# Completion semaphores for the query/key part stores in the QKV projection, and the waits on them in the projection and attention phases

A Trainium2 kernel in raw Bass, reviewed for correctness before it was run.

## The reference

~~~python
import numpy as np
import jax
import jax.numpy as jnp
def _softmax(x, axis=-1):
    return jax.nn.softmax(x, axis=axis)
def _gelu(x):
    return jax.nn.gelu(x, approximate=True)
def _silu(x):
    return jax.nn.silu(x)
def _sigmoid(x):
    return jax.nn.sigmoid(x)
def _layernorm(x, axis=-1, eps=1e-05):
    m = jnp.mean(x, axis=axis, keepdims=True)
    v = jnp.var(x, axis=axis, keepdims=True)
    return (x - m) / jnp.sqrt(v + eps)
def _scatter_add(tgt, idx, src, axis=0):
    return tgt.at[idx].add(src)
def _segment_sum(src, seg, n):
    return jax.ops.segment_sum(src, seg, n)
kernel_name = 'mk_flamingo_gated_d2_seqx_r4_af06a6'
def setup_inputs(seed: int=0):
    np.random.seed(seed)
    _w = jnp.asarray
    def _rec_inputs():
        import jax
        import jax.numpy as jnp
        _rk = jax.random.key(seed)
        x = -0.0003929 + 0.9999 * jax.random.normal(jax.random.fold_in(_rk, 1), (2, 1024, 256), jnp.float32)
        _lenS = 1024 - jax.random.randint(jax.random.fold_in(_rk, 7), (2,), 0, max(1, 1024 // 4) + 1, jnp.int32)
        _lenS2 = 77 - jax.random.randint(jax.random.fold_in(_rk, 8), (2,), 0, max(1, 77 // 4) + 1, jnp.int32)
        _ctx_2048P = jax.random.normal(jax.random.fold_in(_rk, 11), (2, 16, 512), jnp.float32)
        _ctx_2048c = jax.random.dirichlet(jax.random.fold_in(_rk, 511), 0.3 * jnp.ones((16,), jnp.float32), (2, 77))
        _ctx_2048t = jnp.einsum('bsk,bkd->bsd', _ctx_2048c, _ctx_2048P)
        _ctx_2048t = _ctx_2048t * jax.lax.rsqrt(jnp.mean(jnp.square(_ctx_2048t)) + 1e-12) * 0.953939
        ctx_2048 = 4.13588e-05 + 0.999923 * (_ctx_2048t + 0.3 * jax.random.normal(jax.random.fold_in(_rk, 611), (2, 77, 512), jnp.float32))
        _validS = jnp.arange(1024)[None, :] < _lenS[:, None]
        _validS2 = jnp.arange(77)[None, :] < _lenS2[:, None]
        _causal = jnp.tril(jnp.ones((1024, 1024), dtype=bool))
        mask_BxS2_if0 = jnp.where(jnp.ones((2, 77), dtype=bool), 4, 0).astype(jnp.int32)
        _g = jax.random.normal(jax.random.fold_in(_rk, 9001), (2, 2), jnp.float32)
        _g = jnp.sign(_g) * jnp.maximum(jnp.abs(_g), 1.0) + (_g == 0) * 1.0
        g_xattn = _g[0]
        g_ffn = _g[1]
        return (x, ctx_2048, mask_BxS2_if0, g_xattn, g_ffn)
    x, ctx_2048, mask_BxS2_if0, g_xattn, g_ffn = _rec_inputs()
    def _L0_xattn_setup():
        import jax, jax.numpy as jnp
        import numpy as np
        B, L, P = (4, 1024, 256)
        D_MODEL = 256
        D_GLOBAL = 512
        HEADDIM = 32
        EPSILON = 0.001
        RMS_EPS = 1e-05
        def rmsnorm(x, g, eps=RMS_EPS):
            var = jnp.mean(jnp.square(x), axis=-1, keepdims=True)
            return x * jax.lax.rsqrt(var + eps) * g
        def _hnet_depool(h, h_patch_full, patch_lens):
            h_patch = h_patch_full[..., :D_MODEL]
            bsz, plen = (h_patch.shape[0], h_patch.shape[1])
            seqlen = h.shape[1]
            logp = jnp.full((bsz, plen), -EPSILON, dtype=jnp.float32)
            bidx = jnp.cumsum(patch_lens, axis=1) - 1
            boundary_mask = jnp.zeros((bsz, seqlen), dtype=jnp.int32)
            boundary_mask = boundary_mask.at[jnp.arange(bsz)[:, None], bidx].set(1)
            dt = (-jnp.log(-jnp.expm1(logp))).astype(h_patch.dtype)
            x = h_patch / dt[..., None]
            n_heads = D_MODEL // HEADDIM
            A = -jnp.ones((n_heads,), dtype=jnp.float32)
            bcoef = jnp.exp(logp).astype(h_patch.dtype)
            x4 = x.reshape(bsz, plen, n_heads, HEADDIM)
            a = jnp.exp(dt[:, :, None] * A[None, None, :])
            u = (dt * bcoef)[:, :, None, None] * x4
            a_b = jnp.broadcast_to(a[..., None], u.shape)
            def comb(lft, rgt):
                aL, uL = lft
                aR, uR = rgt
                return (aL * aR, uL * aR + uR)
            _, s = jax.lax.associative_scan(comb, (a_b, u), axis=1)
            depool = s.reshape(bsz, plen, D_MODEL)
            plug = jnp.clip(jnp.cumsum(boundary_mask, axis=1) - 1, 0, plen - 1)
            depool_out = depool[jnp.arange(bsz)[:, None], plug]
            return depool_out + h
        key = jax.random.key(seed)
        k1, k2, k3, k4 = jax.random.split(key, 4)
        embeds = jax.random.normal(k1, (B, L, D_MODEL), dtype=jnp.float32)
        patch_embeds = jax.random.normal(k2, (B, P, D_GLOBAL), dtype=jnp.float32)
        patch_lens = jnp.full((B, P), L // P, dtype=jnp.int64)
        W_in = jax.random.normal(k3, (D_MODEL, D_MODEL), dtype=jnp.float32) * 0.02
        b_in = jnp.zeros((D_MODEL,), dtype=jnp.float32)
        g_res = jnp.ones((D_MODEL,), dtype=jnp.float32)
        g_init = jnp.ones((D_GLOBAL,), dtype=jnp.float32)
        return {'embeds': embeds, 'patch_embeds': patch_embeds, 'patch_lens': patch_lens, 'W_in': W_in, 'b_in': b_in, 'g_res': g_res, 'g_init': g_init}
    _L0_xattn_all = _L0_xattn_setup()
    _L0_xattn_in = {k: v for k, v in _L0_xattn_all.items() if k in ('W_in', 'b_in', 'g_res', 'g_init')}
    del _L0_xattn_all
    def _L0_ffn_setup():
        import jax, jax.numpy as jnp
        import numpy as np
        NEG_INF = jnp.float32(-1000000000.0)
        def _router(x, Wr, br, top_k=2):
            logits = jnp.einsum('bsd,de->bse', x, Wr) + br
            _, top_idx = jax.lax.top_k(logits, top_k)
            num_experts = logits.shape[-1]
            mask = jnp.any(top_idx[..., None] == jnp.arange(num_experts), axis=-2)
            sparse_logits = jnp.where(mask, logits, NEG_INF)
            weights = jax.nn.softmax(sparse_logits, axis=-1)
            return (weights, top_idx, mask)
        key = jax.random.key(seed)
        ks = jax.random.split(key, 8)
        B, S, D, E, H = (4, 512, 256, 8, 1024)
        sd = 1.0 / np.sqrt(D)
        sh = 1.0 / np.sqrt(H)
        x = jax.random.normal(ks[0], (B, S, D), dtype=jnp.float32)
        Wr = jax.random.normal(ks[1], (D, E), dtype=jnp.float32) * sd
        br = jnp.zeros((E,), dtype=jnp.float32)
        W1 = jax.random.normal(ks[2], (E, D, H), dtype=jnp.float32) * sd
        b1 = jnp.zeros((E, H), dtype=jnp.float32)
        W2 = jax.random.normal(ks[3], (E, H, D), dtype=jnp.float32) * sh
        b2 = jnp.zeros((E, D), dtype=jnp.float32)
        return {'x': x, 'Wr': Wr, 'br': br, 'W1': W1, 'b1': b1, 'W2': W2, 'b2': b2}
    _L0_ffn_all = _L0_ffn_setup()
    _L0_ffn_in = {k: v for k, v in _L0_ffn_all.items() if k in ('Wr', 'br', 'W1', 'b1', 'W2', 'b2')}
    del _L0_ffn_all
    def _L1_xattn_setup():
        import jax, jax.numpy as jnp
        import numpy as np
        NUM_HEADS = 16
        key = jax.random.key(seed)
        ks = jax.random.split(key, 5)
        dim = 256
        B, N, N_c = (4, 256, 64)
        x = jax.random.normal(ks[0], (B, N, dim), dtype=jnp.float32)
        context = jax.random.normal(ks[1], (B, N_c, 2 * dim), dtype=jnp.float32)
        w_qkv = jax.random.normal(ks[2], (3 * dim, dim), dtype=jnp.float32) * 0.02
        w_proj = jax.random.normal(ks[3], (dim, dim), dtype=jnp.float32) * 0.02
        b_proj = jax.random.normal(ks[4], (dim,), dtype=jnp.float32) * 0.02
        return {'x': x, 'context': context, 'w_qkv': w_qkv, 'w_proj': w_proj, 'b_proj': b_proj}
    _L1_xattn_all = _L1_xattn_setup()
    _L1_xattn_in = {k: v for k, v in _L1_xattn_all.items() if k in ('w_qkv', 'w_proj', 'b_proj')}
    del _L1_xattn_all
    def _L1_ffn_setup():
        import jax, jax.numpy as jnp
        import numpy as np
        E = 32
        K = 4
        H = 256
        I = 192
        ROUTED_SCALING_FACTOR = 1.0
        key = jax.random.key(seed)
        k0, k1, k2, k3, k4, k5 = jax.random.split(key, 6)
        return {'hidden_states': jax.random.normal(k0, (1, 512, H), jnp.float32), 'gate_w': jax.random.normal(k1, (E, H), jnp.float32) * 0.02, 'w1': jax.random.normal(k2, (E, H, I), jnp.float32) * 0.02, 'w3': jax.random.normal(k3, (E, H, I), jnp.float32) * 0.02, 'w2': jax.random.normal(k4, (E, I, H), jnp.float32) * 0.02, 'e_bias': jax.random.normal(k5, (E,), jnp.float32) * 0.02}
    _L1_ffn_all = _L1_ffn_setup()
    _L1_ffn_in = {k: v for k, v in _L1_ffn_all.items() if k in ('gate_w', 'w1', 'w3', 'w2', 'e_bias')}
    del _L1_ffn_all
    return {'x': x, 'ctx_2048': ctx_2048, 'mask_BxS2_if0': mask_BxS2_if0, 'g_xattn': g_xattn, 'g_ffn': g_ffn, 'L0_xattn_W_in': _L0_xattn_in['W_in'], 'L0_xattn_b_in': _L0_xattn_in['b_in'], 'L0_xattn_g_res': _L0_xattn_in['g_res'], 'L0_xattn_g_init': _L0_xattn_in['g_init'], 'L0_ffn_Wr': _L0_ffn_in['Wr'], 'L0_ffn_br': _L0_ffn_in['br'], 'L0_ffn_W1': _L0_ffn_in['W1'], 'L0_ffn_b1': _L0_ffn_in['b1'], 'L0_ffn_W2': _L0_ffn_in['W2'], 'L0_ffn_b2': _L0_ffn_in['b2'], 'L1_xattn_w_qkv': _L1_xattn_in['w_qkv'], 'L1_xattn_w_proj': _L1_xattn_in['w_proj'], 'L1_xattn_b_proj': _L1_xattn_in['b_proj'], 'L1_ffn_gate_w': _L1_ffn_in['gate_w'], 'L1_ffn_w1': _L1_ffn_in['w1'], 'L1_ffn_w3': _L1_ffn_in['w3'], 'L1_ffn_w2': _L1_ffn_in['w2'], 'L1_ffn_e_bias': _L1_ffn_in['e_bias']}
def reference(x, ctx_2048, mask_BxS2_if0, g_xattn, g_ffn, L0_xattn_W_in, L0_xattn_b_in, L0_xattn_g_res, L0_xattn_g_init, L0_ffn_Wr, L0_ffn_br, L0_ffn_W1, L0_ffn_b1, L0_ffn_W2, L0_ffn_b2, L1_xattn_w_qkv, L1_xattn_w_proj, L1_xattn_b_proj, L1_ffn_gate_w, L1_ffn_w1, L1_ffn_w3, L1_ffn_w2, L1_ffn_e_bias):
    import jax
    import jax.numpy as jnp
    def _L0_xattn_ref(embeds, patch_embeds, patch_lens, W_in, b_in, g_res, g_init):
        import jax, jax.numpy as jnp
        import numpy as np
        B, L, P = (4, 1024, 256)
        D_MODEL = 256
        D_GLOBAL = 512
        HEADDIM = 32
        EPSILON = 0.001
        RMS_EPS = 1e-05
        def rmsnorm(x, g, eps=RMS_EPS):
            var = jnp.mean(jnp.square(x), axis=-1, keepdims=True)
            return x * jax.lax.rsqrt(var + eps) * g
        def _hnet_depool(h, h_patch_full, patch_lens):
            h_patch = h_patch_full[..., :D_MODEL]
            bsz, plen = (h_patch.shape[0], h_patch.shape[1])
            seqlen = h.shape[1]
            logp = jnp.full((bsz, plen), -EPSILON, dtype=jnp.float32)
            bidx = jnp.cumsum(patch_lens, axis=1) - 1
            boundary_mask = jnp.zeros((bsz, seqlen), dtype=jnp.int32)
            boundary_mask = boundary_mask.at[jnp.arange(bsz)[:, None], bidx].set(1)
            dt = (-jnp.log(-jnp.expm1(logp))).astype(h_patch.dtype)
            x = h_patch / dt[..., None]
            n_heads = D_MODEL // HEADDIM
            A = -jnp.ones((n_heads,), dtype=jnp.float32)
            bcoef = jnp.exp(logp).astype(h_patch.dtype)
            x4 = x.reshape(bsz, plen, n_heads, HEADDIM)
            a = jnp.exp(dt[:, :, None] * A[None, None, :])
            u = (dt * bcoef)[:, :, None, None] * x4
            a_b = jnp.broadcast_to(a[..., None], u.shape)
            def comb(lft, rgt):
                aL, uL = lft
                aR, uR = rgt
                return (aL * aR, uL * aR + uR)
            _, s = jax.lax.associative_scan(comb, (a_b, u), axis=1)
            depool = s.reshape(bsz, plen, D_MODEL)
            plug = jnp.clip(jnp.cumsum(boundary_mask, axis=1) - 1, 0, plen - 1)
            depool_out = depool[jnp.arange(bsz)[:, None], plug]
            return depool_out + h
        h = rmsnorm(embeds, g_res)
        h = jnp.einsum('bld,ed->ble', h, W_in) + b_in
        h_patch = rmsnorm(patch_embeds, g_init)
        return _hnet_depool(h, h_patch, patch_lens)
    def _L0_ffn_ref(x, Wr, br, W1, b1, W2, b2):
        import jax, jax.numpy as jnp
        import numpy as np
        NEG_INF = jnp.float32(-1000000000.0)
        def _router(x, Wr, br, top_k=2):
            logits = jnp.einsum('bsd,de->bse', x, Wr) + br
            _, top_idx = jax.lax.top_k(logits, top_k)
            num_experts = logits.shape[-1]
            mask = jnp.any(top_idx[..., None] == jnp.arange(num_experts), axis=-2)
            sparse_logits = jnp.where(mask, logits, NEG_INF)
            weights = jax.nn.softmax(sparse_logits, axis=-1)
            return (weights, top_idx, mask)
        weights, top_idx, mask = _router(x, Wr, br, top_k=2)
        num_experts = W1.shape[0]
        out = jnp.zeros_like(x)
        for e in range(num_experts):
            h = jax.nn.relu(jnp.einsum('bsd,dh->bsh', x, W1[e]) + b1[e])
            y = jnp.einsum('bsh,hd->bsd', h, W2[e]) + b2[e]
            w = weights[:, :, e] * mask[:, :, e].astype(x.dtype)
            out = out + y * w[:, :, None]
        return out
    def _L1_xattn_ref(x, context, w_qkv, w_proj, b_proj):
        import jax, jax.numpy as jnp
        import numpy as np
        NUM_HEADS = 16
        B, N, C = x.shape
        H = NUM_HEADS
        D = C // H
        scale = D ** (-0.5)
        qkv = (x @ w_qkv.T).reshape(B, N, 3, H, D).transpose(2, 0, 3, 1, 4)
        q, k, v = (qkv[0], qkv[1], qkv[2])
        N_c = context.shape[1]
        kv = context.reshape(B, N_c, 2, H, D).transpose(2, 0, 3, 1, 4)
        extra_k, extra_v = (kv[0], kv[1])
        k = jnp.concatenate([extra_k, k], axis=2)
        v = jnp.concatenate([extra_v, v], axis=2)
        dtype = q.dtype
        attn = jnp.einsum('bhnd,bhmd->bhnm', q * scale, k).astype(jnp.float32)
        attn = jax.nn.softmax(attn, axis=-1).astype(dtype)
        out = jnp.einsum('bhnm,bhmd->bhnd', attn, v)
        out = out.transpose(0, 2, 1, 3).reshape(B, N, C)
        return out @ w_proj.T + b_proj
    def _L1_ffn_ref(hidden_states, gate_w, w1, w3, w2, e_bias):
        import jax, jax.numpy as jnp
        import numpy as np
        E = 32
        K = 4
        H = 256
        I = 192
        ROUTED_SCALING_FACTOR = 1.0
        orig_shape = hidden_states.shape
        x = hidden_states.reshape(-1, orig_shape[-1])
        T = x.shape[0]
        router_logits = x @ gate_w.T
        scores = jax.nn.sigmoid(router_logits.astype(jnp.float32))
        _, topk_ids = jax.lax.top_k(scores + e_bias[None, :], K)
        topk_w = jnp.take_along_axis(scores, topk_ids, axis=1)
        topk_w = topk_w / jnp.sum(topk_w, axis=1, keepdims=True)
        combine = jnp.zeros((T, E), jnp.float32).at[jnp.arange(T)[:, None], topk_ids].add(topk_w)
        g = jnp.einsum('th,ehi->tei', x, w1)
        u = jnp.einsum('th,ehi->tei', x, w3)
        a = jax.nn.silu(g) * u * combine[:, :, None].astype(x.dtype)
        out = jnp.einsum('tei,eih->th', a, w2)
        out = out * ROUTED_SCALING_FACTOR
        return out.reshape(orig_shape)
    x = x + jnp.tanh(g_xattn[0]) * _L0_xattn_ref(_layernorm(x, axis=-1), ctx_2048, mask_BxS2_if0, L0_xattn_W_in, L0_xattn_b_in, L0_xattn_g_res, L0_xattn_g_init)
    x = x + jnp.tanh(g_ffn[0]) * _L0_ffn_ref(_layernorm(x, axis=-1), L0_ffn_Wr, L0_ffn_br, L0_ffn_W1, L0_ffn_b1, L0_ffn_W2, L0_ffn_b2)
    x = x + jnp.tanh(g_xattn[1]) * _L1_xattn_ref(_layernorm(x, axis=-1), ctx_2048, L1_xattn_w_qkv, L1_xattn_w_proj, L1_xattn_b_proj)
    x = x + jnp.tanh(g_ffn[1]) * _L1_ffn_ref(_layernorm(x, axis=-1), L1_ffn_gate_w, L1_ffn_w1, L1_ffn_w3, L1_ffn_w2, L1_ffn_e_bias)
    return x
_drawn_inputs = setup_inputs
def setup_inputs(seed=0):
    import zlib
    import numpy as np
    out = dict(_drawn_inputs(seed))
    spreads = {'g_ffn': (-1.0, 0.6),
     'L0_xattn_b_in': (0.0, 0.1),
     'L0_xattn_g_res': (1.0, 0.2),
     'L0_xattn_g_init': (1.0, 0.2),
     'L0_ffn_br': (0.0, 0.1),
     'L0_ffn_b1': (0.0, 0.27),
     'L0_ffn_b2': (0.0, 0.1)}
    factors = {'L1_xattn_b_proj': 4.247,
     'L1_ffn_gate_w': 8.0,
     'L1_ffn_w1': 8.0,
     'L1_ffn_w3': 8.0,
     'L1_ffn_w2': 8.0,
     'L1_ffn_e_bias': 8.0}
    for name, (base, spread) in spreads.items():
        noise = np.random.default_rng([zlib.crc32(name.encode()), seed]).standard_normal(out[name].shape)
        drawn = base * np.exp(spread * noise) if base else spread * noise
        out[name] = jnp.asarray(drawn.astype(out[name].dtype))
    for name, factor in factors.items():
        out[name] = (out[name] * factor).astype(out[name].dtype)
    return out
~~~

## The kernel before

This version failed with a semaphore race:

~~~text
SemaphoreRace: Activation (I-4523) waits for semaphore $118 qkv_stored0 >= 16, which can be met by SP (I-4201) (incremented it to 16) and also by SP (I-4209) (incremented it to 32): on hardware the wait may pass after either.
~~~

Parts that the change does not touch are left out, as marked.

~~~python
from contextlib import ExitStack, contextmanager
import numpy as np
import concourse.bass as bass
from concourse import mybir
F32 = mybir.dt.float32
BF16 = mybir.dt.bfloat16
F16 = mybir.dt.float16
U32 = mybir.dt.uint32
I32 = mybir.dt.int32
ALU = mybir.AluOpType
ACT = mybir.ActivationFunctionType
AX = mybir.AxisListType
P = 128
B, S, D = 2, 1024, 256
DK = D // P
NTOK = B * S
NTILE = NTOK // P
TPB = S // P
CL, CD = 77, 512
HB = 512
E0, K0, H0 = 8, 2, 1024
HK0 = H0 // P
E1, K1, I1 = 32, 4, 192
IH = I1 // 2
NT0 = (NTOK * K0 - E0) // P + E0
NT1 = (NTOK * K1 - E1) // P + E1
RING0, RING1 = 3, 4
HEADS, HD = 16, D // 16
GH = 4
NGRP = B * HEADS // GH
KEYS = CL + S
MT = 1 + TPB
QB = (0, 0, 1, 1, 0, 2)
KB = (0, 1, 0, 1, 2, 0)
XCH = 4
CNTB, DEPB = 4, 3
QROWS = len(QB) * HD
AROWS = QROWS + 3
LN_EPS = 1e-5
RMS_EPS = 1e-5
PATCH_EPS = 1e-3
# ... lines 42 to 45 left out
ARENA = W2_1 + E1 * 2 * D * 4
LOGITS_AT = 3 * 4 * D * 4
TOP = ARENA - (DK * D + D + DK * E1) * 4
W2_TOP = (TOP - W2_1) // (2 * D * 4)
EARLY = 26
# ... lines 51 to 53 left out
class Chain:
    def __init__(self, eng, sem, carrier=None):
        self.eng, self.sem, self.base, self.k, self.it, self.per, self.carrier = eng, sem, 0, 0, None, 0, carrier
    def __call__(self, ins):
        self.k += 1
        ins.then_inc(self.sem, 1)
        at = self.base + self.k
        self.eng.wait_ge(self.sem, at if self.it is None else self.it * self.per + at)
        if self.carrier is not None:
            self.eng.sem_inc(self.carrier, 1)
    @contextmanager
    def turns(self, it, per, times):
# ... lines 66 to 68 left out
        self.base, self.k, self.it = self.base + per * times, 0, None
def tile_loop(eng, n, ring, body):
    for j in range(ring + 1):
        body(j, j % ring, j // ring, j == 0, False)
    turns = (n - 2 - ring) // ring
    with eng.Fori(1, 1 + turns) as t:
        for u in range(ring):
            body(t * ring + (1 + u), (1 + u) % ring, t + (1 + u) // ring, False, False)
    for j in range(1 + ring + turns * ring, n):
        body(j, j % ring, j // ring, False, j == n - 1)
def skewed(eng, turns, ahead, behind):
    ahead(0)
    with eng.Fori(0, turns - 1) as t:
        ahead(t + 1)
        behind(t)
# ... lines 84 to 94 left out
def make_env(nc, ctx, a, out):
    e = Memory()
    e.nc, e.a, e.out = nc, a, out
    def sb(name, shape, dt=F32):
        return ctx.enter_context(nc.sbuf_tensor(name, shape, dt))
    e.used = []
    def new_semaphore(name):
        e.used.append(nc.alloc_semaphore(name=name))
        return e.used[-1]
    e.sem = new_semaphore
    e.w0_in, e.w13_early, e.w13_in, e.w2_in = (ctx.enter_context(nc.semaphore(n)) for n in ("w0_in", "w13_early", "w13_in", "w2_in"))
# ... lines 106 to 135 left out
    e.ps = ctx.enter_context(nc.psum_tensor("ps", [P, 8, HB], F32))
    def dram(name, shape, dt=F32):
        return nc.dram_tensor(name, shape, dt, kind="Internal").ap()
    e.xn = [dram("xn0", [NTOK, D]), dram("xn1", [NTOK, D])]
    e.y = [dram("y0", [NTOK * K0 + P, D]), dram("y1", [NT1 * P, D])]
    e.qp = dram("q_parts", [3, D, NTOK], BF16)
    e.kp = dram("k_parts", [3, D, B, KEYS], BF16)
    def carve(off, shape, dt=F32, base=e.arena):
        n = int(np.prod(shape))
# ... lines 145 to 170 left out
    e.dep = carve(o, [B, D]); o += B * D * 4
    e.plug = carve(o, [NTOK], BF16); o += NTOK * 2
    e.winT = carve(o, [DK, D]); o += DK * D * 4
    e.free1 = o
# ... lines 175 to 179 left out
def prepare(e):
# ... lines 181 to 206 left out
    BC = B * CL
# ... lines 208 to 213 left out
    NTR, BIB, TRB = 3, CNTB, 0
    N_CTX, N_WIN, N_SMALL = 3, 4, 8
    wrap = ps[0:CL, BIB + 1, 0:BC + B]
    same = ps[0:CL, TRB, 0:BC].rearrange("p (b q) -> p b q", b=B)
    TURNS_BEFORE_ROOT = (4, 4)
# ... lines 219 to 222 left out
    MIXER_TURNS = len(turn)
# ... lines 224 to 226 left out
    QKV_TURNS = len(turn)
# ... lines 228 to 236 left out
    with nc.Block() as block:
        @block.sync
        def _(sp):
            def load(dst, src, loaded):
                sp.dma_start(dst, src, allow_slow_non_contiguous=True).then_inc(loaded, 16)
            load(lens_i, a["mask_BxS2_if0"].rearrange("b s -> s b"), ctx_in)
            load(e.ctx, a["ctx_2048"].rearrange("b s d -> s b d"), ctx_in)
            load(ginit, a["L0_xattn_g_init"][0:D].partition_broadcast(CL), ctx_in)
            x = a["x"].rearrange("b (t p) d -> p (b t) d", p=P)
            for c in range(XCH):
                tiles = slice(c * NTILE // XCH, (c + 1) * NTILE // XCH)
                load(e.x[:, tiles], x[:, tiles], x_in[c])
            for dst, src in (
                (win, a["L0_xattn_W_in"].rearrange("(k p) d -> p k d", p=P)),
                (gres, a["L0_xattn_g_res"].rearrange("(k p) -> p k", p=P)),
                (e.bin[0:CL, :], a["L0_xattn_b_in"].partition_broadcast(CL)),
                (g4[:, 0:2], a["g_xattn"].partition_broadcast(P)),
            ):
                load(dst, src, win_in)
            load(wqkv, a["L1_xattn_w_qkv"].rearrange("(k p) d -> p k d", p=P), wqkv_in)
            for dst, src in (
                (g4[:, 2:4], a["g_ffn"].partition_broadcast(P)),
                (wproj, a["L1_xattn_w_proj"].rearrange("(k p) d -> p k d", p=P)),
# ... lines 260 to 265 left out
            ):
                load(dst, src, small_in)
            sp.dma_start(e.b2bc, a["L0_ffn_b2"].rearrange("e d -> (e d)").partition_broadcast(P).rearrange("p (e d) -> p e d", d=D)).then_inc(e.w0_in, 16)
            for ex in range(E0):
# ... lines 270 to 297 left out
        def _(pe):
# ... lines 299 to 316 left out
            for b in range(B):
                pe.wait_ge(begun_ready, b + 1)
                for h in range(S // HB):
                    nc.tensor.matmul(ps[0:CL, CNTB + 2 * b + h, :], counts_bc[:, b, :], begun[:, b, h * HB:(h + 1) * HB], start=True, stop=True)
            pe.wait_ge(small_in, 16 * N_SMALL)
            turns(QKV_TURNS, len(turn))
        @block.scalar
        def _(act):
            def copies(first, end):
                for n in range(first, end):
                    rows, dst, scale = turn[n][1:]
                    act.wait_ge(tr_raw, n + 1)
                    if scale is None:
                        nc.scalar.activation(dst, ps[:, TRB + n % NTR, 0:rows], ACT.Copy).then_inc(tr_done, 1)
                    else:
                        nc.scalar.activation(dst, ps[:, TRB + n % NTR, 0:rows], ACT.Copy, scale=scale).then_inc(tr_done, 1)
            act.wait_ge(var_ready, 1)
            nc.scalar.activation(cm[:, 6, :], cm[:, 5, :], ACT.Sqrt).then_inc(std_ready, 1)
# ... lines 335 to 397 left out
def depool_mixer(e):
# ... lines 399 to 402 left out
    U = 4
    TURNS = NTILE // U
# ... lines 405 to 481 left out
def router(e, layer):
# ... lines 483 to 489 left out
    U, R = 4, 8
    stored = [sem(nm + f"xn_stored{r}") for r in range(R)]
    xn = e.carve(0, [R, D], base=e.scr)
    xT = e.carve(R * D * 4, [U, DK, P], base=e.scr)
    e.logits = e.carve(LOGITS_AT, [NTILE, ne], base=e.scr)
    with nc.Block() as block:
# ... lines 496 to 511 left out
        def _(act):
            def norm(i):
                if i >= R:
                    act.wait_ge(stored[i % R], 16)
                    act.wait_ge(xT_raw, i - R + 1)
                nc.scalar.activation(xn[:, i % R, :], e.x[:, i, :], ACT.Identity, scale=e.rstd[:, i:i + 1], bias=e.shift[:, i:i + 1]).then_inc(xn_ready, 1)
# ... lines 518 to 529 left out
        def _(sp):
            for i in range(NTILE):
                sp.wait_ge(xn_ready, i + 1)
                sp.dma_start(e.xn[layer][i * P:(i + 1) * P, :], xn[:, i % R, :]).then_inc(stored[i % R], 16)
            for r in range(R):
                sp.wait_ge(stored[r], 16 * (NTILE // R))
        @block.tensor
        def _(pe):
# ... lines 538 to 553 left out
def route(e, layer):
# ... lines 555 to 557 left out
    step, act_in, act_out, pool_step = (sem(nm + n) for n in ("step", "act_in", "act_out", "pool_step"))
    mask_ready, rank_raw, first_ready, first_raw, parts_ready = (sem(nm + n) for n in ("mask", "rank_raw", "first", "first_raw", "parts"))
    off_ready, row_ready, col_ready, pick_used, token_raw = (sem(nm + n) for n in ("off_ready", "row_ready", "col_ready", "pick_used", "token_raw"))
    ring = RING1 * D * 4
# ... lines 562 to 571 left out
    N, NQ = NTILE * ne, NTILE * kk
    W, WA = 4, (1, 2)
    TURNS = NQ // W
# ... lines 575 to 585 left out
    row1 = buf([NTILE, kk]); minus_row1 = buf([NTILE, kk])
    choice_rows = NTOK if layer == 0 else 0
    spare = buf([1])
    w = buf([NTILE, kk]); tot = buf([NTILE])
# ... lines 590 to 600 left out
    with nc.Block() as block:
# ... lines 602 to 607 left out
        def _(pool):
            g_ = nc.gpsimd
            g_.iota(row1, pattern=[[P, NTILE], [choice_rows, kk]], base=1, channel_multiplier=1, allow_small_or_imprecise_dtypes=True)
            g_.iota(minus_row1, pattern=[[-P, NTILE], [-choice_rows, kk]], base=-1, channel_multiplier=-1, allow_small_or_imprecise_dtypes=True)
            g_.iota(spare, pattern=[[0, 1]], base=NTOK * kk + 1, channel_multiplier=1, allow_small_or_imprecise_dtypes=True).then_inc(pool_step, 1)
        @block.scalar
        def _(act):
# ... lines 615 to 636 left out
        def _(dve):
# ... lines 638 to 712 left out
            if layer == 0:
                v.scalar_tensor_tensor(e.row_u[:], none, -1.0, row, ALU.add, ALU.add)
            v.tensor_scalar(e.token_u[:, 0:nt].bitcast(I32), row_i, NTOK - 1, None, ALU.bitwise_and)
            dve.wait_ge(first_raw, 1)
            v.tensor_copy(e.expert[0:1, :], ps[0:1, 2, 0:P])
# ... lines 718 to 736 left out
def move_tiles(e, layer, block, gathered, tcol_ready, y_ready=None, y_stored=None):
    nt, ring = ((NT0, RING0), (NT1, RING1))[layer]
    carrier = e.sem(f"ga{layer}_carrier")
    LAG = 2 + ring
# ... lines 741 to 774 left out
def experts0(e):
# ... lines 776 to 784 left out
    HH = H0 // HB
    HALF = HK0 // HH
    XB, HB0, TB, YB = 0, 1, 3, 5
    with nc.Block() as block:
        move_tiles(e, 0, block, gathered, tcol_ready, y_ready, y_stored)
        @block.tensor
        def _(pe):
# ... lines 792 to 805 left out
            def body(j, r, turn, first, last):
                ex = pe.value_load(e.expert[0:1, bass.ds(j, 1)], min_val=0, max_val=E0 - 1)
                pe.wait_ge(xT_ready, j + 1)
                for n in range(HH):
                    for k in range(DK):
                        ins = nc.tensor.matmul(ps[:, HB0 + n, :], xT[:, k, :], e.w1[:, ex, k, n * HB:(n + 1) * HB], start=(k == 0), stop=(k == DK - 1))
                    ins.then_inc(h_raw, 1)
                if not last:
# ... lines 814 to 825 left out
        def _(act):
# ... lines 827 to 829 left out
            def body(j, r, turn, first, last):
                for n in range(HH):
                    act.wait_ge(h_raw, j * HH + n + 1)
                    nc.scalar.activation(h[:, n * HB:(n + 1) * HB], ps[:, HB0 + n, :], ACT.Copy).then_inc(h_copied, 1)
                if not last:
                    copy_x(j + 1)
# ... lines 836 to 867 left out
def experts1(e):
# ... lines 869 to 879 left out
    XB, GB, TB, YB = 0, 2, 4, 6
# ... lines 881 to 989 left out
def combine(e, layer):
# ... lines 991 to 993 left out
    U = 4
    got = [sem(nm + f"got{u}") for u in range(U)]
    step, added, stored = sem(nm + "step"), sem(nm + "added"), sem(nm + "stored")
    yg = e.carve(0, [U, kk, D], base=e.scr)
    TURNS = NTILE // U
    loads = 16 if layer == 0 else 16 * kk
    last_layer = layer == 1
    with nc.Block() as block:
        if layer == 0:
            @block.sync
            def _(sp):
                y = e.y[0][0:NTOK * kk, :].rearrange("(k i p) d -> p i k d", k=kk, p=P)
                def load(t):
                    for u in range(U):
# ... lines 1008 to 1032 left out
                            if k == 0:
                                dve.wait_ge(got[u], t * loads + loads)
                            else:
                                dve.wait_ge(step, t * (U * (kk - 1)) + (pair * (kk - 1) + (k - 1) * 2 + (u - pair) + 1))
                            v.scalar_tensor_tensor(e.x[:, i, :], yg[:, u, k, :], e.gate[:, i, k:k + 1], e.x[:, i, :],
                                                   ALU.mult, ALU.add).then_inc(step if k < kk - 1 else added, 1)
                    if not last_layer:
                        for u in (pair, pair + 1):
                            i = t * U + u
                            dve.wait_ge(added, i + 1)
                            v.bn_stats(e.stats[:, i, :], e.x[:, i, :])
        if last_layer:
            @block.scalar
            def _(act):
                o = e.out.rearrange("b (t p) d -> p (b t) d", p=P)
                with act.Fori(0, NTILE) as i:
                    act.wait_ge(added, i + 1)
                    act.dma_start(o[:, i, :], e.x[:, i, :]).then_inc(stored, 16)
                act.wait_ge(stored, 16 * NTILE)
def attention_buffers(e):
    def place(start, end):
        at = [start]
        def buf(shape, dt=F32):
            got = e.carve(at[0], shape, dt)
            at[0] += int(np.prod(shape)) * (2 if dt in (BF16, F16) else 4)
            assert at[0] <= end, (at[0], end)
            return got
        return buf
    k_at = TOP - GH * (KEYS + 1) * 2
    assert k_at >= e.free0
    q_aug0 = place(e.b2_at, e.wqkv_at)([2, GH, HB], BF16)
    k_aug0 = place(k_at, TOP)([GH, KEYS + 1], BF16)
    v_at = ATT0 + B * MT * D * 4
    e.v_all = place(ATT0, v_at)([B, MT, D])
    buf = place(v_at, e.b2_at)
    e.xn_a = buf([4, D]); e.xT_a = buf([2, DK, HB]); e.parts = [buf([4, 3, HB], BF16), e.carve(0, [4, 3, HB], BF16, base=e.scr)]; e.left = buf([4, HB])
    buf = place(v_at, e.b2_at)
    e.q_aug = [q_aug0, buf([2, GH, HB], BF16)]
    e.k_aug = [k_aug0, buf([GH, KEYS + 1], BF16)]
    prob1 = buf([GH, HB])
    e.v_g = [buf([MT, GH, HD + 1]) for _ in range(2)]
    e.oT = buf([HB])
    buf = place(e.wqkv_at, k_at)
    e.prob = [buf([GH, HB]), prob1]
    e.mx = buf([2 * GH, TPB // 2, 3]).rearrange("p (c h) t k -> p c h t k", c=2); e.row_max = buf([GH, TPB // 2]); e.neg_all = buf([P], BF16); e.rest = buf([GH, TPB // 2]); e.negT = buf([P], BF16)
    e.neg = e.neg_all[:, 0:3 * GH * TPB // 2].rearrange("p (n h t) -> p n h t", n=3, h=GH)
    e.rec = buf([TPB // 2, GH])
    e.sums = buf([TPB // 2, GH, HD + 1])
    e.att = e.carve(0, [NTILE, D], base=e.scr)
def project_qkv(e):
    nc, ps, sem, a = e.nc, e.ps, e.sem, e.a
    step, var_ready, std_ready, shift_ready = (sem("qkv_" + n) for n in ("step", "var", "std", "shift"))
    xn_ready, xT_raw, xT_ready, v_raw, v_done = (sem("qkv_" + n) for n in ("xn_ready", "xT_raw", "xT_ready", "v_raw", "v_done"))
    unit_raw, part0, left1, part1, unit_done = (sem("qkv_" + n) for n in ("unit_raw", "part0", "left1", "part1", "unit_done"))
    stored = e.qkv_stored = [sem(f"qkv_stored{n}") for n in range(4)]
    e.loaded = [sem(f"at_loaded{u}") for u in range(2)]
    e.q2_loaded = [sem(f"at_q2_loaded{u}") for u in range(2)]
    ones_set = sem("qkv_ones_set")
    e.unit_done = unit_done
    U = 4
    CH = NTOK // HB
    kp = e.kp.rearrange("c (k p) b t -> k p b c t", p=P)
    SCALE = (float(HD) ** -0.5, 1.0)
    XB, VB, UB = 0, 2, 4
    with nc.Block() as block:
        @block.gpsimd
        def _(pool):
            nc.gpsimd.memset(e.k_aug[0][QROWS:AROWS, :, :], 1.0).then_inc(ones_set, 1)
            pool.wait_ge(ones_set, 1)
            for ex in range(0, EARLY, 2):
                load_w13(e, pool, ex, e.w13_early, 2)
        @block.sync
        def _(sp):
            for n in range(4):
                sp.wait_ge(unit_done, n + 1)
                sp.dma_start(kp[n % DK, :, n // DK, :, 0:CL], e.parts[1][:, n, :, 0:CL]).then_inc(stored[n], 16)
            for c in range(CH - 1):
                store_chunk(e, sp, c)
                if c * HB == S:
                    for n in range(4):
                        sp.wait_ge(stored[n], 16 * (c + 1))
                    load_group(e, sp, 0, 0)
        @block.tensor
        def _(pe):
            for n in range(4):
                nc.tensor.transpose(ps[:, UB + n, 0:CL], e.ctx[:, n // DK, (n % DK) * P:(n % DK + 1) * P], e.ident[0:CL, 0:CL]).then_inc(unit_raw, 1)
            def turn(c):
                for u in range(U):
                    i = c * U + u
                    pe.wait_ge(xn_ready, i + 1)
                    if i >= 2:
                        pe.wait_ge(xT_ready, i - 1)
                    for k in range(DK):
                        last = nc.tensor.transpose(ps[:, XB + i % 2, k * P:(k + 1) * P], e.xn_a[:, u, k * P:(k + 1) * P], e.ident[:])
                    last.then_inc(xT_raw, 1)
            turn(0)
            for c in range(CH):
                if 0 < c < CH - 1:
                    turn(c + 1)
                for u in range(U):
                    i = c * U + u
                    pe.wait_ge(xT_ready, i + 1)
                    if i >= 2:
                        pe.wait_ge(v_done, i - 1)
                    for k in range(DK):
                        last = nc.tensor.matmul(ps[:, VB + i % 2, 0:D], e.xT_a[:, c % 2, k, u * P:(u + 1) * P], e.wqkvT[:, k, 2 * D:3 * D], start=(k == 0), stop=(k == DK - 1))
                    last.then_inc(v_raw, 1)
                if c == 0:
                    turn(1)
                for n in range(4):
                    pe.wait_ge(left1, c * 4 + n + 1)
                    for k in range(DK):
                        last = nc.tensor.matmul(ps[:, UB + n, :], e.wqkvT[:, k, n * P:(n + 1) * P], e.xT_a[:, c % 2, k, :], start=(k == 0), stop=(k == DK - 1))
                    last.then_inc(unit_raw, 1)
        @block.scalar
        def _(act):
            act.wait_ge(var_ready, 1)
            nc.scalar.activation(e.std[:], e.ve[:], ACT.Sqrt).then_inc(std_ready, 1)
            def norm(c):
                for u in range(U):
                    i = c * U + u
                    if c > 0:
                        act.wait_ge(xT_raw, i - U + 1)
                    nc.scalar.activation(e.xn_a[:, u, :], e.x[:, i, :], ACT.Identity, scale=e.rstd[:, i:i + 1], bias=e.shift[:, i:i + 1]).then_inc(xn_ready, 1)
            def copy(c):
                for u in range(U):
                    i = c * U + u
                    act.wait_ge(xT_raw, i + 1)
                    nc.scalar.activation(e.xT_a[:, c % 2, :, u * P:(u + 1) * P], ps[:, XB + i % 2, 0:D].rearrange("p (k t) -> p k t", k=DK), ACT.Copy).then_inc(xT_ready, 1)
            def first_parts(c, w):
                for n in range(4):
                    i = (c + 1) * 4 + n
                    act.wait_ge(unit_raw, i + 1)
                    if c > 0:
                        act.wait_ge(stored[n], c * 16)
                    nc.scalar.activation(e.parts[c % 2][:, n, 0, 0:w], ps[:, UB + n, 0:w], ACT.Copy, scale=SCALE[n // DK] if c >= 0 else 1.0).then_inc(part0, 1)
            def second_parts(c, w):
                for n in range(4):
                    act.wait_ge(left1, (c + 1) * 4 + n + 1)
                    nc.scalar.activation(e.parts[c % 2][:, n, 1, 0:w], e.left[:, n, 0:w], ACT.Copy).then_inc(part1, 1)
            act.wait_ge(shift_ready, 1)
            norm(0)
            copy(0)
            first_parts(-1, CL)
            second_parts(-1, CL)
            norm(1)
            copy(1)
            for c in range(CH):
                if c + 2 < CH:
                    norm(c + 2)
                first_parts(c, HB)
                if c + 2 < CH:
                    copy(c + 2)
                second_parts(c, HB)
        @block.vector
        def _(dve):
            v = nc.vector
            ch = Chain(dve, step)
            moments(ch, nc, e.stats, D, e.mean[:], e.var[:], e.ve[:], [e.tmp[:, n, :] for n in range(4)], LN_EPS)
            v.engine_nop().then_inc(var_ready, 1)
            dve.wait_ge(std_ready, 1)
            ch(v.reciprocal(e.rstd[:], e.std[:]))
            v.scalar_tensor_tensor(e.shift[:], e.mean[:], -1.0, e.rstd[:], ALU.mult, ALU.mult).then_inc(shift_ready, 1)
            for b in range(B):
                v.tensor_copy(e.v_all[0:CL, b, 0, :], e.ctx[:, b, D:2 * D])
            def left(c, w):
                for n in range(4):
                    dve.wait_ge(part0, (c + 1) * 4 + n + 1)
                    if c >= 0:
                        dve.wait_ge(unit_done, c * 4 + n + 1)
                    v.scalar_tensor_tensor(e.left[:, n, 0:w], ps[:, UB + n, 0:w], SCALE[n // DK] if c >= 0 else 1.0, e.parts[c % 2][:, n, 0, 0:w],
                                           ALU.mult, ALU.subtract).then_inc(left1, 1)
            def third_parts(c, w):
                for n in range(4):
                    dve.wait_ge(part1, (c + 1) * 4 + n + 1)
                    v.tensor_tensor(e.parts[c % 2][:, n, 2, 0:w], e.left[:, n, 0:w], e.parts[c % 2][:, n, 1, 0:w], ALU.subtract).then_inc(unit_done, 1)
            def values(c):
                for u in range(U):
                    i = c * U + u
                    dve.wait_ge(v_raw, i + 1)
                    v.tensor_copy(e.v_all[:, i // TPB, 1 + i % TPB, :], ps[:, VB + i % 2, 0:D]).then_inc(v_done, 1)
            values(0)
            left(-1, CL)
            third_parts(-1, CL)
            for c in range(CH):
                left(c, HB)
                if c + 1 < CH:
                    values(c + 1)
                third_parts(c, HB)
def store_chunk(e, sp, c):
    qp = e.qp.rearrange("c (k p) t -> k p c t", p=P)
    kp = e.kp.rearrange("c (k p) b t -> k p b c t", p=P)
    b, t0 = divmod(c * HB, S)
    for n in range(4):
        sp.wait_ge(e.unit_done, (c + 1) * 4 + n + 1)
        dst = qp[n, :, :, c * HB:(c + 1) * HB] if n < DK else kp[n - DK, :, b, :, CL + t0:CL + t0 + HB]
        sp.dma_start(dst, e.parts[c % 2][:, n, :, :]).then_inc(e.qkv_stored[n], 16)
def batch_of(g):
    return g // (NGRP // B), g % (NGRP // B)
def load_group(e, sp, g, u):
    qv = e.qp.rearrange("c (g h r) t -> c g r h t", h=GH, r=HD)
    kv = e.kp.rearrange("c (g h r) b t -> c g r h b t", h=GH, r=HD)
    b, gg = batch_of(g)
    for n, (cq, ck) in enumerate(zip(QB, KB)):
        rows = slice(n * HD, (n + 1) * HD)
        sp.dma_start(e.q_aug[u][rows, 0, :, :], qv[cq, gg, :, :, bass.ds(b * S, HB)]).then_inc(e.loaded[u], 16)
        sp.dma_start(e.k_aug[u][rows, :, 0:KEYS], kv[ck, gg, :, :, b, :]).then_inc(e.loaded[u], 16)
    for n, cq in enumerate(QB):
        sp.dma_start(e.q_aug[u][n * HD:(n + 1) * HD, 1, :, :], qv[cq, gg, :, :, bass.ds(b * S + HB, HB)]).then_inc(e.q2_loaded[u], 16)
def load_w2(e, eng, ex):
    eng.dma_start(e.w2b[0:IH, ex, :, :], e.a["L1_ffn_w2"][ex].rearrange("(k p) d -> p k d", p=IH)).then_inc(e.w2_in, 16)
def load_w13(e, eng, ex, loaded, n=1):
    for at, name in ((0, "L1_ffn_w1"), (I1, "L1_ffn_w3")):
        eng.dma_start(e.w13[:, ex:ex + n, :, at:at + I1], e.a[name][ex:ex + n].rearrange("e (k p) i -> p e k i", p=P)).then_inc(loaded, 16)
STEPS = 2 * MT
HT = TPB // 2
MAXES = 2 * GH * HT
LATE, NEXT, AHEAD = 0, 1, 2
HALF_AT, PREV_AT = MT + 1, 1
INVERT = 3
SPREAD = (2, 3, 4, 4, 3, 4, 3, 4, 4, 3, 3, 4, 4, 3, 4, 4, 4, 4)
SPLIT_AT = {LATE: 5, NEXT: 14}
BEFORE = 3 * GH
SPREAD_FIRST = (3, 3, 3, 3, 4, 4) + (4,) * 12
SPLIT_AT_FIRST = {LATE: 6, NEXT: 14}
def attend(e):
    nc, ps, sem = e.nc, e.ps, e.sem
    loaded, q2_loaded = e.loaded, e.q2_loaded
    max_in = [sem(f"at_max_in{c}") for c in range(2)]
    v_ready, ones_set, psum_set = sem("at_v_ready"), sem("at_ones_set"), sem("at_psum_set")
    max_raw, max_done, misc_raw, misc_done = (sem("at_" + n) for n in ("max_raw", "max_done", "misc_raw", "misc_done"))
    rows_max, neg_ready, negT_ready = sem("at_rows_max"), sem("at_neg_ready"), sem("at_negT_ready")
    step, carrier = sem("at_step"), sem("at_carrier")
    s_raw, p_ready, pv_done = sem("at_s_raw"), sem("at_p_ready"), sem("at_pv_done")
    half_out, half_inverted, half_done = (sem("at_half_" + n) for n in ("out", "inverted", "done"))
    MAXB, NMAXB, SB, NSB, AB, MB = 0, 3, 3, 3, 6, 7
    PARTS = len(QB)
    TURN_FIRST = MAXES + BEFORE // 2 - 1
    PROLOGUE, PER_GROUP = HT + BEFORE // (2 * GH) + 1, TPB + 4
    def misc_before(g):
        if isinstance(g, int) and g == 0:
            return PROLOGUE
        return g * PER_GROUP + (HT + HT // 2)
    def maxima_before(g):
        if isinstance(g, int) and g == 0:
            return MAXES + BEFORE
        return g * (2 * MAXES) + (MAXES + MAXES // 2)
    def groups(eng, body):
        body(0, 0, True, False)
        with eng.Fori(0, (NGRP - 2) // 2) as t:
            for u in range(2):
                body(t * 2 + (1 + u), (1 + u) % 2, False, False)
        body(NGRP - 1, (NGRP - 1) % 2, False, True)
    def key_rows(mt):
        return (0, CL) if mt == 0 else (CL + (mt - 1) * P, P)
    def half(which, g, u):
        return (g, u, 1) if which == LATE else (g + 1, 1 - u, which - NEXT)
    def maxima_at(s, first, last):
        spread = SPREAD_FIRST if first else SPREAD
        late = MAXES - BEFORE if first else MAXES // 2
        for pos in range(sum(spread[:s]), sum(spread[:s + 1])):
            which = LATE if pos < late else NEXT if pos < late + MAXES else AHEAD
            if not (last and which != LATE):
                yield pos, which, pos + MAXES - late if which == LATE else pos - late - (which - NEXT) * MAXES
    def split_at(s, first, last):
        return [which for which, at in (SPLIT_AT_FIRST if first else SPLIT_AT).items() if at == s and not (last and which != LATE)]
    def odds_at(s, first, last):
        for which in split_at(s - 1, first, last):
            yield "turn", which, 0
        for pos, which, n in maxima_at(s, first, last):
            if n % (2 * GH) == 2 * GH - 1:
                yield "ctx", which, n // (2 * GH)
        if s == PREV_AT and not first:
            yield "half", 1, 0
        if s == HALF_AT:
            yield "half", 0, 0
    class Odds:
        def __init__(self):
            self.base, self.n = 0, 0
        def at(self, base):
            self.base, self.n = base, 0
        def next(self):
            self.n += 1
            return self.base + (self.n - 1)
    with nc.Block() as block:
        @block.sync
        def _(sp):
            def maxima(g, u, c):
                sp.wait_ge(negT_ready, g * 2 + (1 + c))
                for n in range(3):
                    sp.dma_start(e.q_aug[u][QROWS + n:QROWS + n + 1, c].rearrange("o h (t n) -> o (h t) n", n=P),
                                 e.negT[n * GH * HT:(n + 1) * GH * HT, :]).then_inc(max_in[c], 16)
            store_chunk(e, sp, NTOK // HB - 1)
            for n in range(4):
                sp.wait_ge(e.qkv_stored[n], 16 * (NTOK // HB + 1))
            maxima(0, 0, 0)
            def body(g, u, first, last):
                if not last:
                    if not first:
                        sp.wait_ge(s_raw, g * (GH * STEPS))
                    load_group(e, sp, g + 1, 1 - u)
                maxima(g, u, 1)
                if not last:
                    maxima(g + 1, 1 - u, 0)
            groups(sp, body)
        @block.gpsimd
        def _(pool):
            g_ = nc.gpsimd
            ch = Chain(pool, step, carrier)
            for u in range(2):
                ch(g_.memset(e.v_g[u][:, :, :, HD:HD + 1], 1.0))
            ch(g_.memset(e.neg_all, 0.0))
            def values(g, u):
                b, gg = batch_of(g)
                cols = e.v_all[:, b, :, bass.ds(gg * (GH * HD), GH * HD)]
                g_.tensor_copy(e.v_g[u][0:CL, 0, :, 0:HD], cols[0:CL, 0, :].rearrange("p (h r) -> p h r", h=GH)).then_inc(v_ready, 1)
                for mt in range(1, MT):
                    pool.wait_ge(v_ready, g * MT + mt)
                    pool.sem_inc(carrier, 1)
                    g_.tensor_copy(e.v_g[u][:, mt, :, 0:HD], cols[:, mt, :].rearrange("p (h r) -> p h r", h=GH)).then_inc(v_ready, 1)
            def negate(g, c):
                pool.wait_ge(rows_max, g * 2 + (1 + c))
                pool.sem_inc(carrier, 1)
                ch(g_.tensor_scalar(e.rest, e.row_max, -1.0, None, ALU.mult))
                ch(g_.tensor_scalar(e.neg[:, 0], e.rest, 1.0, None, ALU.mult))
                ch(g_.tensor_tensor(e.rest, e.rest, e.neg[:, 0], ALU.subtract))
                ch(g_.tensor_scalar(e.neg[:, 1], e.rest, 1.0, None, ALU.mult))
                g_.tensor_tensor(e.neg[:, 2], e.rest, e.neg[:, 1], ALU.subtract).then_inc(neg_ready, 1)
            def normalise(b, gg, c, count):
                pool.wait_ge(half_inverted, count)
                pool.sem_inc(carrier, 1)
                for t in range(HT):
                    ins = g_.tensor_tensor(e.att[:, b * TPB + (c * HT + t), bass.ds(gg * (GH * HD), GH * HD)].rearrange("p (h r) -> p h r", h=GH),
                                           e.sums[:, t, :, 0:HD], e.rec[:, t, :].unsqueeze(2).broadcast_to([P, GH, HD]), ALU.mult)
                    if t < HT - 1:
                        ch(ins)
                ins.then_inc(half_done, 1)
            values(0, 0)
            for n in range(4):
                pool.wait_ge(e.qkv_stored[n], 16 * (NTOK // HB + 1))
            pool.wait_ge(v_ready, MT)
            g_.memset(e.k_aug[1][QROWS:AROWS, :, :], 1.0).then_inc(ones_set, 1)
            pool.wait_ge(ones_set, 1)
            negate(0, 0)
            def body(g, u, first, last):
                if not last:
                    if not first:
                        pool.wait_ge(pv_done, g * STEPS)
                        pool.sem_inc(carrier, 1)
                    values(g + 1, 1 - u)
                if not first:
                    normalise(*batch_of(g - 1), 1, g * 2)
                negate(g, 1)
                normalise(*batch_of(g), 0, g * 2 + 1)
                if not last:
                    negate(g + 1, 0)
            body(0, 0, True, False)
            with pool.Fori(0, (NGRP - 2) // 2) as t:
                with ch.turns(t, 2 * (2 * 4 + 2 * (HT - 1)), (NGRP - 2) // 2):
                    for u in range(2):
                        body(t * 2 + (1 + u), (1 + u) % 2, False, False)
            body(NGRP - 1, (NGRP - 1) % 2, False, True)
            normalise(*batch_of(NGRP - 1), 1, NGRP * 2)
        @block.tensor
        def _(pe):
            odds = Odds()
            def odd():
                n = odds.next()
                if not (isinstance(n, int) and n == 0):
                    pe.wait_ge(misc_done, n)
            def maximum(g, u, c, n, pos, before):
                th, k = divmod(n, 2)
                t, h = divmod(th, GH)
                if pos >= NMAXB:
                    pe.wait_ge(max_done, before + (pos - NMAXB + 1))
                elif pos == 0 and not (isinstance(before, int) and before == 0):
                    pe.wait_ge(max_done, before)
                nc.tensor.matmul(ps[:, MAXB + pos % NMAXB, :], e.q_aug[u][0:QROWS, c, h, t * P:(t + 1) * P],
                                 e.k_aug[u][0:QROWS, h, CL + k * HB:CL + (k + 1) * HB], start=True, stop=True).then_inc(max_raw, 1)
            def context_max(u, c, t):
                odd()
                for h in range(GH):
                    ins = nc.tensor.matmul(ps[:, MB, h * CL:(h + 1) * CL], e.q_aug[u][0:QROWS, c, h, t * P:(t + 1) * P],
                                           e.k_aug[u][0:QROWS, h, 0:CL], start=True, stop=True)
                ins.then_inc(misc_raw, 1)
            def turn_maxima(g, c):
                pe.wait_ge(neg_ready, g * 2 + (1 + c))
                odd()
                nc.tensor.transpose(ps[:, MB, 0:P // 2].bitcast(BF16), e.neg_all, e.identb[:]).then_inc(misc_raw, 1)
            def turn_half(count):
                pe.wait_ge(half_out, count)
                odd()
                for t in range(HT):
                    ins = nc.tensor.transpose(ps[:, MB, t * P:(t + 1) * P], e.oT[:, t * P:(t + 1) * P], e.ident[:])
# ... lines 1427 to 1608 left out
def project_out(e):
    nc, ps, sem, a = e.nc, e.ps, e.sem, e.a
    in_ready, aT_raw, aT_ready, o_raw, biased, x_new = (sem("pj_" + n) for n in ("in_ready", "aT_raw", "aT_ready", "o_raw", "biased", "x_new"))
    U = 4
# ... lines 1613 to 1615 left out
    TURNS = NTILE // U
# ... lines 1617 to 1691 left out
NAMES = ("x", "ctx_2048", "mask_BxS2_if0", "g_xattn", "g_ffn", "L0_xattn_W_in", "L0_xattn_b_in", "L0_xattn_g_res", "L0_xattn_g_init",
         "L0_ffn_Wr", "L0_ffn_br", "L0_ffn_W1", "L0_ffn_b1", "L0_ffn_W2", "L0_ffn_b2", "L1_xattn_w_qkv", "L1_xattn_w_proj",
         "L1_xattn_b_proj", "L1_ffn_gate_w", "L1_ffn_w1", "L1_ffn_w3", "L1_ffn_w2", "L1_ffn_e_bias")
def kernel(**inputs):
# ... lines 1696 to 1699 left out
    aps = {n: nc.dram_tensor("in_" + n, arrays["in_" + n].shape, mybir.dt.from_np(arrays["in_" + n].dtype), kind="ExternalInput").ap() for n in NAMES}
    out = nc.dram_tensor("out", (B, S, D), F32, kind="ExternalOutput").ap()
# ... lines 1702 to 1704 left out
~~~

## The change

The projection phase splits each query/key chunk into three bf16 parts, keeps them in two alternating `e.parts` buffers, and stores them to DRAM from the sync queue. Stores of consecutive chunks can be in flight together, so the change gives each parts buffer and unit its own completion semaphore, eight instead of four. The scalar engine then waits only for the previous store out of the buffer it is about to refill. The first group load and the start of attention wait on matching per-buffer totals, with the latter gathered in the helper `projections_stored`.

~~~diff
--- before.py
+++ after.py
@@ -1083,9 +1083,9 @@
     nc, ps, sem, a = e.nc, e.ps, e.sem, e.a
     step, var_ready, std_ready, shift_ready = (sem("qkv_" + n) for n in ("step", "var", "std", "shift"))
     xn_ready, xT_raw, xT_ready, v_raw, v_done = (sem("qkv_" + n) for n in ("xn_ready", "xT_raw", "xT_ready", "v_raw", "v_done"))
     unit_raw, part0, left1, part1, unit_done = (sem("qkv_" + n) for n in ("unit_raw", "part0", "left1", "part1", "unit_done"))
-    stored = e.qkv_stored = [sem(f"qkv_stored{n}") for n in range(4)]
+    stored = e.qkv_stored = [[sem(f"qkv_stored{n}_{u}") for u in range(4)] for n in range(2)]
     e.loaded = [sem(f"at_loaded{u}") for u in range(2)]
     e.q2_loaded = [sem(f"at_q2_loaded{u}") for u in range(2)]
     ones_set = sem("qkv_ones_set")
     e.unit_done = unit_done
@@ -1104,14 +1104,14 @@
         @block.sync
         def _(sp):
             for n in range(4):
                 sp.wait_ge(unit_done, n + 1)
-                sp.dma_start(kp[n % DK, :, n // DK, :, 0:CL], e.parts[1][:, n, :, 0:CL]).then_inc(stored[n], 16)
+                sp.dma_start(kp[n % DK, :, n // DK, :, 0:CL], e.parts[1][:, n, :, 0:CL]).then_inc(stored[1][n], 16)
             for c in range(CH - 1):
                 store_chunk(e, sp, c)
                 if c * HB == S:
                     for n in range(4):
-                        sp.wait_ge(stored[n], 16 * (c + 1))
+                        sp.wait_ge(stored[(c - 1) % 2][n], 16 * ((c + 1) // 2 + 1))
                     load_group(e, sp, 0, 0)
         @block.tensor
         def _(pe):
             for n in range(4):
@@ -1163,9 +1163,9 @@
                 for n in range(4):
                     i = (c + 1) * 4 + n
                     act.wait_ge(unit_raw, i + 1)
                     if c > 0:
-                        act.wait_ge(stored[n], c * 16)
+                        act.wait_ge(stored[c % 2][n], (c + 1) // 2 * 16)
                     nc.scalar.activation(e.parts[c % 2][:, n, 0, 0:w], ps[:, UB + n, 0:w], ACT.Copy, scale=SCALE[n // DK] if c >= 0 else 1.0).then_inc(part0, 1)
             def second_parts(c, w):
                 for n in range(4):
                     act.wait_ge(left1, (c + 1) * 4 + n + 1)
@@ -1225,9 +1225,9 @@
     b, t0 = divmod(c * HB, S)
     for n in range(4):
         sp.wait_ge(e.unit_done, (c + 1) * 4 + n + 1)
         dst = qp[n, :, :, c * HB:(c + 1) * HB] if n < DK else kp[n - DK, :, b, :, CL + t0:CL + t0 + HB]
-        sp.dma_start(dst, e.parts[c % 2][:, n, :, :]).then_inc(e.qkv_stored[n], 16)
+        sp.dma_start(dst, e.parts[c % 2][:, n, :, :]).then_inc(e.qkv_stored[c % 2][n], 16)
 def batch_of(g):
     return g // (NGRP // B), g % (NGRP // B)
 def load_group(e, sp, g, u):
     qv = e.qp.rearrange("c (g h r) t -> c g r h t", h=GH, r=HD)
@@ -1313,8 +1313,12 @@
             self.base, self.n = base, 0
         def next(self):
             self.n += 1
             return self.base + (self.n - 1)
+    def projections_stored(eng):
+        for n in range(2):
+            for unit in range(4):
+                eng.wait_ge(e.qkv_stored[n][unit], 16 * (NTOK // HB // 2 + n))
     with nc.Block() as block:
         @block.sync
         def _(sp):
             def maxima(g, u, c):
@@ -1322,10 +1326,9 @@
                 for n in range(3):
                     sp.dma_start(e.q_aug[u][QROWS + n:QROWS + n + 1, c].rearrange("o h (t n) -> o (h t) n", n=P),
                                  e.negT[n * GH * HT:(n + 1) * GH * HT, :]).then_inc(max_in[c], 16)
             store_chunk(e, sp, NTOK // HB - 1)
-            for n in range(4):
-                sp.wait_ge(e.qkv_stored[n], 16 * (NTOK // HB + 1))
+            projections_stored(sp)
             maxima(0, 0, 0)
             def body(g, u, first, last):
                 if not last:
                     if not first:
@@ -1367,10 +1370,9 @@
                     if t < HT - 1:
                         ch(ins)
                 ins.then_inc(half_done, 1)
             values(0, 0)
-            for n in range(4):
-                pool.wait_ge(e.qkv_stored[n], 16 * (NTOK // HB + 1))
+            projections_stored(pool)
             pool.wait_ge(v_ready, MT)
             g_.memset(e.k_aug[1][QROWS:AROWS, :, :], 1.0).then_inc(ones_set, 1)
             pool.wait_ge(ones_set, 1)
             negate(0, 0)
~~~

## The check

The check is the build for the chip, then a run in the instruction-level simulator with its race detector on. The run must end, and the outputs must be finite and agree with the reference within bounds. The ways it can end:

A. it passes
B. a data race: two accesses to the same memory (SBUF, PSUM or DRAM) that nothing orders, a PSUM bank conflict among them
C. a semaphore race: a wait that different increments can meet, or an increment or clear that is not ordered with a wait and can change what the wait sees
D. deadlock or hang: instructions wait on each other for ever, whether the build finds the cycle, the simulator stops, or the run times out
E. NaN or inf turns up in an output or on the way
F. wrong values: finite, but they differ from the reference by more than the check allows
G. a read of memory that was never written or still holds another tile's data, or an access out of bounds
H. the build refuses the kernel: no space, an operand or instruction that the hardware rules do not allow, or a check of the builder such as low-precision accumulation
I. the chip stops the program with an error

## The review, before the run

CH = NTOK // HB = 4. Stores are the context (call it c = -1) and chunks 0 to 2 in `project_qkv`, then chunk 3 in `attend`.

**Increment totals.** Per unit, `stored[1]` gets 16 (context), 32 (c=1) and 48 (c=3). `stored[0]` gets 16 (c=0) and 32 (c=2). `projections_stored` asks for `16 * (NTOK // HB // 2 + n)`, which is 32 for n=0 and 48 for n=1. Both are exact final values.

**Refill waits.** `act.wait_ge(stored[c % 2][n], (c + 1) // 2 * 16)` works out as follows.
- c=1: `stored[1]` ≥ 16, the context store.
- c=2: `stored[0]` ≥ 16, the chunk 0 store.
- c=3: `stored[1]` ≥ 32, the chunk 1 store.
- c=0 needs no wait, since it is the first use of `parts[0]`.

Each is the last store out of the buffer being overwritten.

**Can a later increment meet a wait?** The next store on the same semaphore is chunk c itself. It waits for `unit_done` ≥ (c+1)*4+n+1. That comes from `third_parts(c)`, which needs `part1`, which ACT issues after this very wait. So at most one store per semaphore is in flight, and the reported race is closed. This is the skill's rule "DMA: Bandwidth & Descriptors": one semaphore per in-flight slot, not one per stream.

**The SP wait before `load_group(e, sp, 0, 0)`.** This is the place that deserves the least trust. It runs at c=2 and waits for `stored[1]` ≥ 16*((3)//2+1) = 32, so the context and chunk 1 have landed. The load also reads chunk 0, whose semaphore SP has not waited on by then.
- The order comes indirectly. ACT's `first_parts(2)` waits for `stored[0][n]` ≥ 16 for all four units. `second_parts(2)` and DVE's `third_parts(2)` follow it.
- SP has waited for all four of those `unit_done` counts inside `store_chunk(e, sp, 2)`. Chunk 0 is therefore complete for SP.
- The chunk 2 store may still be in flight. It writes query columns 1024:1536 and keys of b=1, while group 0 reads columns 0:1024 and b=0, so they are disjoint.
- No increment to 48 can meet this wait, because SP issues chunk 3 afterwards.

**Parts buffers within a chunk.** ACT writes parts 0 and 1, and DVE writes part 2 after `part1`. SP reads after `unit_done`. `left` is rewritten only after `unit_done` of the previous chunk. Safe.

**Overlays in attention.** Relative to `v_at`, `parts[0]` spans 12288–24576.
- `k_aug[1]` (8192–17008) overlaps it. Pool's memset and SP's loads come after `projections_stored`.
- `prob1` (17008–25200) overlaps it too. Its writer is not shown, but scores need the shift rows that SP sends through `max_in` after `projections_stored(sp)`.
- `v_g` starts at 25200, so the early memsets and `values(0, 0)` touch no parts.
- `e.att` shares `e.scr` with `parts[1]`. Pool writes it only after `projections_stored(pool)`.

**PSUM.** Banks 0–1 are guarded by `xT_ready`, 2–3 by `v_done` and 4–7 by `left1`. ACT and DVE reads of one unit bank are ordered by `part0`. No change here.

**Deadlock.** SP issues the context, c=0 and c=1 stores before any wait on their completion. ACT's c=3 wait needs only the chunk 1 store, already issued by then. No cycle.

**Build.** Four more semaphores are allocated. The old first one was number 118, and the visible later phases look well short of 256. All visible uses of `e.qkv_stored` take the nested index. A leftover flat use in the unseen part of `attend` would break the build.

**Numerics.** Data, layouts and arithmetic are unchanged. The remaining risk is a fault later in the run that the old failure hid. The visible `loaded`, `q2_loaded` and `max_in` schemes look consistent.

Chances: A 74%, B 7%, C 8%, D 3%, E 1%, F 3%, G 2%, H 2%, I 0%.

Forecast: A

## The result

The version passed the check.

## Why

The earlier run decides the main point. It stopped at ACT's wait `qkv_stored0 >= 16`, which two SP increments could meet, one to 16 and one to 32. That fits the context store and the chunk 0 store sharing one count while both could be in flight. The change gives them separate semaphores, and the run passes.

**Refill of a parts buffer.** The line is `act.wait_ge(stored[c % 2][n], (c + 1) // 2 * 16)`. It asks for 16 on `stored[1]` at c=1 (context), 16 on `stored[0]` at c=2 (chunk 0) and 32 on `stored[1]` at c=3 (chunk 1). Each is the last store out of the buffer about to be overwritten.

The next increment of the same semaphore belongs to chunk c's own store. That store waits at `sp.wait_ge(e.unit_done, (c + 1) * 4 + n + 1)`. `third_parts(c)` provides this count after `part1`, which ACT signals after all four refill waits of that chunk. So only one store per semaphore is in flight, and the full count has one meaning.

A small slip would be to count the context store on `stored[0]`, although it reads `e.parts[1]`. ACT's c=1 wait for 16 on `stored[1]` would come first in the chain. Its remaining sources would be the chunk 1 and chunk 3 stores, which both need ACT to go on: a deadlock (not run).

**SP's wait before the first group load.** At c=2, `16 * ((c + 1) // 2 + 1)` is 32 on `stored[1]`, so the context and chunk 1 have landed. Chunk 0 has no direct wait here. ACT's `first_parts(2)` waits for `stored[0]` at 16 on all four units. `second_parts(2)` and `third_parts(2)` follow, and SP has passed the resulting `unit_done` counts 13 to 16 in `store_chunk(e, sp, c)`.

The chunk 2 store may still run, but it writes batch 1 and group 0 reads batch 0. Had the old amount `16 * (c + 1)` = 48 stayed on `stored[1]`, SP would wait in `project_qkv` for the chunk 3 store, which SP itself issues later in `attend`: a hang (not run).

**Start of attention.** `eng.wait_ge(e.qkv_stored[n][unit], 16 * (NTOK // HB // 2 + n))` asks for 32 and 48, the final totals of two and three stores. Pool then sets `e.k_aug[1]`, which overlays `parts[0]`, and later writes `e.att`, which overlays `parts[1]` in `e.scr`. Without `+ n`, the wait for 32 on `stored[1]` would no longer cover the chunk 3 store (not run).

**What is not settled.** Before `projections_stored(pool)`, Pool already reads `e.v_all`, written by DVE. It also sets columns of `e.v_g`, which overlays `e.left`. No semaphore wait in the printed lines orders these with the projection. The end of one `nc.Block()` and the start of the next is the likely order. The pass agrees with that, but no printed line shows what the boundary emits.

The old wait before `load_group` also asked for 48 on a count that the chunk 2 store could raise to 64. It reads as a second semaphore race, but the earlier run's message names only the ACT wait.

## On a chip

No run on a chip is shown. The Trainium skill's page "DMA: Bandwidth & Descriptors" says that a DMA raises its semaphore engine by engine and that only the full 16 means the data has landed; by the code, each changed wait asks for a full count with at most one store in flight on its semaphore, so that hazard looks closed there too. Real timing, and the order at the block boundary that the printed code does not spell out, stay open.

## The review in hindsight

The forecast was right. The deciding step was "So at most one store per semaphore is in flight", reached by following `unit_done` back through `third_parts` and `part1` to ACT's own wait. The second useful step was the indirect proof for chunk 0 before `load_group`, where no direct wait exists.

There is one real gap. The review wrote "`v_g` starts at 25200, so the early memsets and `values(0, 0)` touch no parts" and stopped there. That is true of `parts`, but `e.left` spans 24576 to 32768 from `v_at`, so both `v_g` buffers overlay it. `values(0, 0)` also reads `e.v_all` with no wait on DVE. By the printed lines both rest on the order between the two blocks, which the review did not name. The change does not touch this, and the pass bears it out, but the overlay check was incomplete.

## What to carry to other kernels

When several DMAs count on one semaphore, ask for each wait whether a later DMA can already be in flight; if so, consider a semaphore for each buffer slot, and check that the next DMA on a slot cannot be issued before the wait for its previous one has passed. After splitting a count, recompute every wait from the list of stores on that slot, including a first odd one such as the context store, and compare the last waits with the final totals. Where a reader no longer waits on one of the stores directly, find the chain of waits that still covers it. For overlaid buffers, check every earlier tenant of the bytes, not only the one the change is about.
